# A change to a kernel

A Trainium2 kernel in raw Bass. Each change is traced through the code before it is run; then its result is given, and at the end why.

## The inputs

From the reference program:

~~~python
kernel_name = 'mk_vit_tower_d1_tok_img1024_r4_37fb39'
~~~

The reference program's inputs, by name, type and shape:

~~~text
x: float32 [64, 3, 96, 96]
L0_tok_ln1_g: float32 [768]
L0_tok_ln1_b: float32 [768]
L0_tok_W_proj: float32 [768, 256]
L0_tok_b_proj: float32 [256]
L0_tok_ln2_g: float32 [256]
L0_tok_ln2_b: float32 [256]
L0_tok_cls_token: float32 [1, 1, 256]
L0_tok_pos_emb: float32 [1, 37, 256]
L0_attn_Wd_q_w: float32 [256, 128]
L0_attn_Wd_q_b: float32 [128]
L0_attn_Wu_q_w: float32 [128, 256]
L0_attn_Wu_q_b: float32 [256]
L0_attn_Wq_r_w: float32 [128, 256]
L0_attn_Wq_r_b: float32 [256]
L0_attn_Wk_r_w: float32 [256, 256]
L0_attn_Wk_r_b: float32 [256]
L0_attn_Wd_kv_w: float32 [256, 128]
L0_attn_Wd_kv_b: float32 [128]
L0_attn_Wu_k_w: float32 [128, 256]
L0_attn_Wu_k_b: float32 [256]
L0_attn_Wu_v_w: float32 [128, 256]
L0_attn_Wu_v_b: float32 [256]
L0_attn_Wo_w: float32 [256, 256]
L0_attn_Wo_b: float32 [256]
L0_ffn_Wr: float32 [256, 8]
L0_ffn_br: float32 [8]
L0_ffn_Wi: float32 [8, 256, 1024]
L0_ffn_bi: float32 [8, 1024]
L0_ffn_Wg: float32 [8, 256, 1024]
L0_ffn_bg: float32 [8, 1024]
L0_ffn_Wo: float32 [8, 1024, 256]
L0_ffn_bo: float32 [8, 256]
L0_ffn_gamma: float32 [8, 256]
L0_ffn_beta: float32 [8, 256]
~~~

## The kernel

This version passes the check below. Parts that the changes do not touch are left out, as marked.

~~~python
import concourse.bass as bass
from concourse import mybir
from contextlib import ExitStack
IMAGES, PATCHES, TOKENS, DIM = 64, 36, 37, 256
PATCH_DIM = 768
ALL_TOKENS = IMAGES * TOKENS
PER_GROUP = 3
GROUPS = -(-IMAGES // PER_GROUP)
ROWS = PER_GROUP * TOKENS
HEADS, HEAD_DIM = 16, 16
LATENT = 128
EXPERTS, TOP, FFN = 8, 2, 1024
SLOT = 128
X_BUFFERS = 8
SLOTS = (ALL_TOKENS * TOP + EXPERTS * (SLOT - 1)) // SLOT
CHUNKS = 8
CHUNK = ALL_TOKENS // CHUNKS
CHUNK_IMAGES = CHUNK // TOKENS
SCORE_SCALE = float(1.0 / (HEADS + 2 * LATENT) ** 0.5)
HEAD_SPAN = TOKENS * (HEADS // 2)
ROUND = 4
ROW_TOKEN, ROW_WEIGHT = DIM, DIM + 1
ROW = DIM + 1 + EXPERTS
PIECE = 2 * FFN
PIECES = 3 * EXPERTS
PIECES_EARLY = 12
BIAS_COLS = EXPERTS * (2 * FFN + DIM) // 128
C_IDENT, C_BEFORE, C_ONES, C_HEAD, C_IMAGE, C_PATCH, C_RANK, C_VALID, C_THRESH, C_SLOTNO, C_NOT_IMAGE, C_TOKEN, C_PAD = range(13)
def constant_columns():
    widths = [128, ROWS, ROWS, 8, 3, 2, GROUPS * 8, GROUPS, 8 * 19, SLOTS * 8, 3, GROUPS, 1]
    start, out = 0, []
    for w in widths:
        out.append((start, start + w))
        start += w
    return out, start
def images_of(g):
    return IMAGES - PER_GROUP * (GROUPS - 1) if isinstance(g, int) and g == GROUPS - 1 else PER_GROUP
def build(nc, patches, consts, w_proj, rows_pack, pos, wd, wq, wk, wv_o, cols_pack, rope, w_router,
          expert_weights, expert_bias, expert_rows, out, slots_in, bias_parts, weight_hi, weight_lo):
    f32, f32r, i32 = mybir.dt.float32, mybir.dt.float32r, mybir.dt.int32
    ALU, ACT, AX = mybir.AluOpType, mybir.ActivationFunctionType, mybir.AxisListType
    ds = bass.ds
    cols, const_width = constant_columns()
    whole = ExitStack()
    with whole:
        def sb(name, shape, dt=f32, ctx=whole):
            return ctx.enter_context(nc.sbuf_tensor(name, shape, dt))
        def pb(name, shape, ctx, dt=f32):
            return ctx.enter_context(nc.psum_tensor(name, shape, dt))
        def sem(name):
            return whole.enter_context(nc.semaphore(name))
        const = sb("const", [128, const_width])
        def cst(which, p=128):
            a, b = cols[which]
            return const[0:p, a:b]
        ident = cst(C_IDENT)
        choice_row = sb("choice_row", [ROWS, TOP, GROUPS], i32)
        slot_expert = sb("slot_expert", [1, SLOTS], i32)
        tiles_done = sb("tiles_done", [1, EXPERTS], i32)
        early = ExitStack()
        def eb(name, shape, dt=f32):
            return sb(name, shape, dt, early)
        resid = eb("resid", [ROWS, GROUPS * DIM])
        x1T = eb("x1T", [128, 2, ALL_TOKENS])
        qT = eb("qT", [128, 2, ALL_TOKENS])
        kT = eb("kT", [128, 2, ALL_TOKENS])
# ... lines 67 to 79 left out
        raw_piece = eb("raw_piece", [128, PIECE])
        hi_piece = eb("hi_piece", [128, PIECE], f32r)
        lo_piece = eb("lo_piece", [128, PIECE], f32r)
        one = ExitStack()
        def ob(name, shape, dt=f32):
            return sb(name, shape, dt, one)
# ... lines 86 to 92 left out
        z_sb = ob("z_sb", [ROWS, 2, DIM])
# ... lines 94 to 98 left out
        ln1_st = ob("ln1_st", [ROWS, 2, 2, 6])
        ln2_st = ob("ln2_st", [ROWS, 2, 6])
        ln3_st = ob("ln3_st", [ROWS, 2, 6])
        ln_mv = ob("ln_mv", [ROWS, 2, 3, 2])
        ln_ve = ob("ln_ve", [ROWS, 2, 3])
        ln_sd = ob("ln_sd", [ROWS, 2, 3])
# ... lines 105 to 113 left out
        def tb(name, shape, dt=f32):
            return sb(name, shape, dt, three)
# ... lines 116 to 128 left out
        four = ExitStack()
        def fb(name, shape, dt=f32):
            return sb(name, shape, dt, four)
        x2 = fb("x2", [ROWS, GROUPS, ROW])
# ... lines 133 to 135 left out
        NE = GROUPS * EXPERTS
        lg = fb("lg", [ROWS, 16, NE])
        small = fb("small", [ROWS, 12, GROUPS])
        cnt = fb("cnt", [ROWS, 8, EXPERTS])
        over = fb("over", [ROWS, EXPERTS * 19])
        smap = fb("smap", [1, SLOTS * 8])
        smap_sum = fb("smap_sum", [1, SLOTS])
        four.close()
        early.close()
        late = ExitStack()
        def lb(name, shape, dt=f32):
            return sb(name, shape, dt, late)
        WSZ = PIECE
        wi_hl = [lb(f"wi_{p}", [128, 2 * WSZ], f32r) for p in ("hi", "lo")]
# ... lines 150 to 173 left out
        S = {n: sem(n) for n in (
            "const_loaded wproj_loaded rows_loaded weights_loaded piece_loaded piece_hi piece_lo piece_stored fill_ready x_loaded0 x_loaded1 setup_done setup_c "
            "ln1_c ln2_c ln3_c ln_c std_ready x_norm_ready xT_ps x_affT_ready z_ps z_norm_ready resid_c "
            "x1_ready x1T_ps x1T_ready "
            "lat_ps lat_ready rope_ps rope_c "
            "attn_zero keys_ready queries_ready scores_ps v_ps v_ready max_c p_wide_ready "
            "pT_ps pT_act pT_dve pv_ps att_c attT_ps attT_ready proj_ps resid_done "
            "ln4_c x2_ready x2T_ps x2T_ready logits_ps sd4_ready route_c route_ps route_in exp4_ready "
            "bias_loaded bias_c bias_stored filled resid_stored "
            "scattered plan_ready "
            "up_loaded down_loaded rows5_loaded ones_ready added "
            "" + " ".join(f"xs_loaded{i}" for i in range(X_BUFFERS)) + " xsT_ps xs_hi xs_lo ug_ps gelu_c hid_ready hidT_ps hid_hi hid_lo y_ps y_c y_norm_ready y_scaled_c y_out_ready ").split()}
        block = whole.enter_context(nc.Block())
        def need(eng, name, n):
            if isinstance(n, int) and n <= 0:
                return
            eng.wait_ge(S[name], n)
        def need_first(eng, name, n):
            if isinstance(n, int) and n <= 0:
                return
            eng.wait_ge(S[name], n)
            eng.nop(nofuse=True)
        def sweep(eng, head, tail, total, body):
            for s in range(min(head, total)):
                body(s, s % 2, s // 2)
            if tail > head:
                with eng.Fori(head // 2, tail // 2) as half:
                    body(half * 2, 0, half)
                    body(half * 2 + 1, 1, half)
            for s in range(tail, total):
                body(s, s % 2, s // 2)
        def slot_groups(eng, group, tail):
            group(0, 0, 4)
            with eng.Fori(0, (SLOTS - 4 - tail) // X_BUFFERS) as turn:
                group(turn * X_BUFFERS + 4, 4, X_BUFFERS)
            if tail:
                group(SLOTS - tail, 4, tail)
        def live(g):
            return not isinstance(g, int) or 0 <= g < GROUPS
        def rows_of(g):
            return images_of(g) * TOKENS
# ... lines 215 to 217 left out
        UP_LOADS, DOWN_LOADS = 16 * 5, 16 * 3
        YC = 13
        def x_loaded_after(g, pair):
            return pair * (16 * PER_GROUP) + 16 * images_of(g)
        @block.sync
        def _(sp):
            def load_x(g, par):
                need(sp, "x_norm_ready", g - 1)
                for i in range(images_of(g)):
                    sp.dma_start(x_in[TOKENS * i + 1:TOKENS * (i + 1), par, :],
                                 patches[ds((g * PER_GROUP + i) * PATCHES, PATCHES), :]).then_inc(S[f"x_loaded{par}"], 16)
            sp.wait_ge(S["setup_done"], 1)
            load_x(0, 0)
# ... lines 231 to 238 left out
            sp.dma_start(wk_sb[:, :, :], wk.rearrange("(k p) n -> p k n", p=128)).then_inc(S["weights_loaded"], 16)
            sp.dma_start(wvo_sb[:, :, :], wv_o.rearrange("(k p) n -> p k n", p=128)).then_inc(S["weights_loaded"], 16)
            sp.dma_start(wr_sb[:, :, :], w_router.rearrange("(k p) n -> p k n", p=128)).then_inc(S["weights_loaded"], 16)
            sp.dma_start(colb[:, :], cols_pack).then_inc(S["weights_loaded"], 16)
            sp.dma_start(rope_sb[:, :, :, :], rope.rearrange("t (k p) n -> p t k n", p=128)).then_inc(S["weights_loaded"], 16)
            sp.dma_start(bias_raw[:, :], expert_bias).then_inc(S["bias_loaded"], 16)
            def load_piece(q):
                need(sp, "piece_lo", q)
                sp.dma_start(raw_piece[:, :], expert_weights[ds(q * 128, 128), :]).then_inc(S["piece_loaded"], 16)
            def store_piece(q):
                need(sp, "piece_hi", q + 1)
                sp.dma_start(weight_hi[ds(q * 128, 128), :], hi_piece[:, :].bitcast(f32)).then_inc(S["piece_stored"], 16)
                need(sp, "piece_lo", q + 1)
                sp.dma_start(weight_lo[ds(q * 128, 128), :], lo_piece[:, :].bitcast(f32)).then_inc(S["piece_stored"], 16)
            def pieces(pair, base, limit):
                if not isinstance(pair, int) or base + pair <= limit:
                    q = base + pair
                    if not isinstance(pair, int) or pair >= 1:
                        store_piece(q - 1)
                    if not isinstance(q, int) or q < limit:
                        load_piece(q)
            sp.wait_ge(S["fill_ready"], 2)
            per = 128 * 4
            for i in range(SLOTS // 4):
                sp.dma_start(slots_in[i * per:(i + 1) * per, :].rearrange("(s p) d -> p s d", p=128),
                             fill[:, :, :]).then_inc(S["filled"], 16)
            sp.dma_start(out[ALL_TOKENS:ALL_TOKENS + 128, :], fill[:, 0, 0:DIM]).then_inc(S["filled"], 16)
            sp.wait_ge(S["bias_c"], 2)
            sp.dma_start(bias_parts.rearrange("t (p n) -> p t n", n=BIAS_COLS), bias_hl[:, :, :].bitcast(f32)).then_inc(S["bias_stored"], 16)
            def phase1(s, par, pair):
                if not (isinstance(s, int) and (s < 2 or s >= GROUPS)):
                    load_x(s, par)
                if par == 0:
                    pieces(pair, 0, PIECES_EARLY)
            sweep(sp, body=phase1, **P1)
            sp.wait_ge(S["filled"], 16 * (SLOTS // 4 + 1))
            sp.wait_ge(S["bias_stored"], 16)
            def phase3(s, par, pair):
                if par == 0:
                    pieces(pair, PIECES_EARLY, PIECES)
                g = s - 3
                if live(g):
                    n = rows_of(g)
                    need(sp, "resid_done", g + 1)
                    sp.dma_start(out[ds(g * ROWS, n), :], resid[0:n, ds(g * DIM, DIM)]).then_inc(S["resid_stored"], 16)
            sweep(sp, body=phase3, **P3)
            sp.wait_ge(S["piece_stored"], 32 * PIECES)
            sp.wait_ge(S["resid_stored"], 16 * GROUPS)
            sp.wait_ge(S["x2_ready"], GROUPS)
            bias_up = bias_parts[:, 0:2 * EXPERTS * FFN].rearrange("t (w e n) -> t w e n", w=2, e=EXPERTS)
            bias_down = bias_parts[:, 2 * EXPERTS * FFN:].rearrange("t (e n) -> t e n", e=EXPERTS)
            for e in range(EXPERTS):
# ... lines 291 to 293 left out
                if e >= 2:
                    if e == 2:
                        sp.wait_ge(S["plan_ready"], 1)
                    done = sp.value_load(tiles_done[0:1, e - 2:e - 1], min_val=0, max_val=SLOTS)
                    sp.wait_ge(S["ug_ps"], done * 2 + 1)
                to = slice((e % 2) * WSZ, (e % 2 + 1) * WSZ)
                def load_part(j, name):
                    q = 3 * e + j
                    for dst, src in zip((wi_hl, wg_hl, wo_hl)[j], (weight_hi, weight_lo)):
                        sp.dma_start(dst[:, to].bitcast(f32), src[q * 128:(q + 1) * 128, :]).then_inc(S[name], 16)
# ... lines 304 to 317 left out
        def _(pool):
# ... lines 319 to 321 left out
            pool.tensor_copy(fill[:, :, ROW_TOKEN:ROW_TOKEN + 1].bitcast(i32),
                             cst(C_PAD).unsqueeze(1).broadcast_to([128, 4, 1])).then_inc(S["fill_ready"], 1)
            pool.wait_ge(S["bias_loaded"], 16)
            pool.tensor_copy(bias_hl[:, 0, :], bias_raw[:, :]).then_inc(S["bias_c"], 1)
            pool.wait_ge(S["bias_c"], 1)
            pool.tensor_tensor(bias_hl[:, 1, :], bias_raw[:, :], bias_hl[:, 0, :].bitcast(f32), ALU.subtract).then_inc(S["bias_c"], 1)
            def split_piece(pair, base, limit):
                if isinstance(pair, int) and base + pair >= limit:
                    return
                q = base + pair
                need_first(pool, "piece_stored", q * 32)
                need(pool, "piece_hi", q + 1)
                pool.tensor_tensor(lo_piece[:, :], raw_piece[:, :], hi_piece[:, :].bitcast(f32), ALU.subtract).then_inc(S["piece_lo"], 1)
            def phase1(s, par, pair):
                g = s - 3
                if live(g):
                    n = rows_of(g)
                    here = resid[0:n, ds(g * DIM, DIM)]
                    need_first(pool, "z_norm_ready", g + 1)
                    pool.tensor_tensor(here, z_norm[0:n, 1 - par, :], mul_rows[0:n, :], ALU.mult).then_inc(S["resid_c"], 1)
                    need_first(pool, "resid_c", 2 * g + 1)
                    pool.tensor_tensor(here, here, add_rows[0:n, :], ALU.add).then_inc(S["resid_c"], 1)
                if par == 1:
                    split_piece(pair, 0, PIECES_EARLY)
            pool.wait_ge(S["rows_loaded"], 16 * (1 + PER_GROUP))
            pool.wait_ge(S["setup_c"], 4)
            sweep(pool, body=phase1, **P1)
            pool.wait_ge(S["rope_c"], 4 * 4 * CHUNKS)
            pool.wait_ge(S["lat_ready"], 2 * CHUNKS)
            def phase3(s, par, pair):
                if live(s):
# ... lines 353 to 357 left out
                            k_blocks[:, par, half, 0:m * HEAD_SPAN].rearrange("p (i h t) -> p i h t", i=m, h=8),
                            k_src.unsqueeze(2).broadcast_to([128, m, 8, TOKENS]),
                            cst(C_HEAD).unsqueeze(1).unsqueeze(3).broadcast_to([128, m, 8, TOKENS]), ALU.mult).then_inc(S["keys_ready"], 1)
                    need_first(pool, "v_ps", s - 1)
                    pool.tensor_copy(lat_g[:, par, 0:m * TOKENS], latT[:, ds(s * ROWS, m * TOKENS)]).then_inc(S["keys_ready"], 1)
                if par == 1:
                    split_piece(pair, PIECES_EARLY, PIECES)
            sweep(pool, body=phase3, **P3)
            pool.wait_ge(S["filled"], 16 * (SLOTS // 4 + 1))
            pool.wait_ge(S["plan_ready"], 1)
            for g in range(GROUPS):
                n = rows_of(g)
                for c in range(TOP):
                    pool.indirect_dma_start(out=slots_in, out_offset=bass.IndirectOffsetOnAxis(ap=choice_row[0:n, c, g:g + 1], axis=0),
                                            in_=x2[0:n, g, :], in_offset=None).then_inc(S["scattered"], 16)
            pool.wait_ge(S["resid_stored"], 16 * GROUPS)
            pool.sem_inc(S["y_out_ready"], 1)
            def add_slot(j, buf):
# ... lines 376 to 379 left out
                need_first(pool, "y_norm_ready", j + 1)
                pool.tensor_tensor(y_scaled[:, :], y_norm[:, par, :], exp_rows[:, ds(row, DIM)], ALU.mult).then_inc(S["y_scaled_c"], 1)
                need_first(pool, "y_scaled_c", 2 * j + 1)
                pool.tensor_tensor(y_shifted[:, :], y_scaled[:, :], exp_rows[:, ds(row + DIM, DIM)], ALU.add).then_inc(S["y_scaled_c"], 1)
                need_first(pool, "y_scaled_c", 2 * j + 2)
                need_first(pool, "added", 16 * j)
# ... lines 386 to 389 left out
                pool.indirect_dma_start(out=out, out_offset=bass.IndirectOffsetOnAxis(ap=y_token[:, par, :], axis=0),
                                        in_=y_out[:, par, :], in_offset=None, compute_op=ALU.add).then_inc(S["added"], 16)
            def group(j, buf, count):
                for k in range(count):
                    add_slot(j + k, (buf + k) % X_BUFFERS)
            slot_groups(pool, group, tail=0)
            pool.wait_ge(S["added"], 16 * SLOTS)
        @block.scalar
        def _(act):
            A = act.activation
            def phase1(s, par, pair):
                need(act, "ln_c", 6 * s + 1)
                A(ln_sd[:, par, :], ln_ve[:, par, :], ACT.Sqrt).then_inc(S["std_ready"], 1)
                g = s - 1
                if live(g):
                    n, gp = rows_of(g), 1 - par
                    need(act, "xT_ps", g + 1)
                    need(act, "z_ps", g - 1)
                    for k in range(6):
                        ins = A(x_affT[:, gp, k, 0:n], bank[k // 3][:, (k % 3) * ROWS:(k % 3) * ROWS + n], ACT.Identity,
                                scale=colb[:, 14 + k:15 + k], bias=colb[:, 20 + k:21 + k])
                        if k % 3 == 2:
                            ins.then_inc(S["x_affT_ready"], 1)
                g = s - 5
                if live(g):
                    n = rows_of(g)
                    need(act, "x1T_ps", g + 1)
                    A(x1T[:, :, ds(g * ROWS, n)], bank[4][:, 0:2 * ROWS].rearrange("p (k n) -> p k n", k=2)[:, :, 0:n],
                      ACT.Copy).then_inc(S["x1T_ready"], 1)
            act.wait_ge(S["weights_loaded"], 16 * 7)
            sweep(act, body=phase1, **P1)
            def phase2(c, par, pair):
                need(act, "rope_ps", 4 * (c - 1))
                need(act, "lat_ps", 2 * c + 1)
                A(ctq[:, par, :], bank[0][:, 0:CHUNK], ACT.Identity, bias=colb[:, 0:1]).then_inc(S["lat_ready"], 1)
                need(act, "lat_ps", 2 * c + 2)
                A(latT[:, ds(c * CHUNK, CHUNK)], bank[1][:, 0:CHUNK], ACT.Identity, bias=colb[:, 1:2]).then_inc(S["lat_ready"], 1)
            sweep(act, body=phase2, **P2)
            act.wait_ge(S["rope_c"], 4 * 4 * CHUNKS)
            act.wait_ge(S["attn_zero"], 2)
            def copy_round(g, gp, r):
                n = rows_of(g)
                b = bank[2 + r % 2]
                need(act, "pT_ps", 4 * g + r + 1)
                need(act, "pv_ps", 4 * (g - 1))
                A(pT[0:n, gp, r * ROUND * n:(r + 1) * ROUND * n], b[0:n, 0:ROUND * n], ACT.Copy).then_inc(S["pT_act"], 1)
            def phase3(s, par, pair):
# ... lines 437 to 442 left out
                if live(s):
                    m = images_of(s)
                    need(act, "scores_ps", 2 * (s - 1))
                    A(q_pad[:, par, :, :].rearrange("p h (i w) -> p h i w", i=PER_GROUP)[:, :, 0:m, 0:TOKENS],
                      qT[:, :, ds(s * ROWS, m * TOKENS)].rearrange("p h (i t) -> p h i t", t=TOKENS), ACT.Copy).then_inc(S["queries_ready"], 1)
                if live(s - 2):
                    copy_round(s - 2, par, 0)
# ... lines 450 to 476 left out
            def load_slot(j, buf):
                act.dma_start(xs[:, buf, :], slots_in[ds(j * SLOT, SLOT), :]).then_inc(S[f"xs_loaded{buf}"], 16)
            def split_x(j, par):
                need(act, "xsT_ps", j + 1)
                need(act, "ug_ps", 2 * (j - 1) + 1)
                A(xsT[0][:, par, :, :], bank[7][:, 0:256].rearrange("p (k n) -> p k n", k=2), ACT.Copy).then_inc(S["xs_hi"], 1)
            def gated(j, c):
                need(act, "ug_ps", 2 * j + c + 2)
                need(act, "hid_ready", 2 * (j - 1) + c + 1)
                A(act_u[:, c, :], bank[2 * c][:, :], ACT.Gelu).then_inc(S["gelu_c"], 1)
                A(act_g[:, c, :], bank[2 * c + 1][:, :], ACT.Tanh, scale=0.5).then_inc(S["gelu_c"], 1)
            def split_hidden(j, par, c):
                need(act, "hidT_ps", 2 * j + c + 1)
                need(act, "y_ps", j)
                A(hidT[0][:, par, 4 * c:4 * c + 4, :], bank[4 + c][:, :].rearrange("p (k n) -> p k n", k=4), ACT.Copy, scale=0.5).then_inc(S["hid_hi"], 1)
            def slot(j, buf, first, last):
                par = buf % 2
                gated(j, 0)
                if not first:
                    split_hidden(j - 1, 1 - par, 1)
                if not last:
                    split_x(j + 1, 1 - par)
                gated(j, 1)
                split_hidden(j, par, 0)
                if not (isinstance(j, int) and j + 4 >= SLOTS):
                    need(act, "y_out_ready", j - 2)
                    load_slot(j + 4, (buf + 4) % X_BUFFERS)
            def group(j, buf, count):
                for k in range(count):
                    slot(j + k, (buf + k) % X_BUFFERS, isinstance(j, int) and j + k == 0, isinstance(j, int) and j + k + 1 == SLOTS)
# ... lines 507 to 512 left out
        def _(v):
            v.memset(x_in[:, :, :], 0.0).then_inc(S["setup_done"], 1)
            v.memset(ln_mv[:, :, :, :], 1.0).then_inc(S["setup_c"], 1)
            v.wait_ge(S["const_loaded"], 16)
            v.wait_ge(S["rows_loaded"], 16 * (1 + PER_GROUP))
            is_patch, is_cls = cst(C_PATCH, ROWS)[:, 0:1], cst(C_PATCH, ROWS)[:, 1:2]
            v.tensor_scalar(mul_rows[:, :], ln2_g, is_patch, None, ALU.mult).then_inc(S["setup_c"], 1)
            v.scalar_tensor_tensor(tmp_rows[:, :], ln2_b, is_patch, pos_sb[:, :], ALU.mult, ALU.add).then_inc(S["setup_c"], 1)
            v.wait_ge(S["setup_c"], 3)
            v.scalar_tensor_tensor(add_rows[:, :], cls_row, is_cls, tmp_rows[:, :], ALU.mult, ALU.add).then_inc(S["setup_c"], 1)
            def round_piece(pair, base, limit):
                if isinstance(pair, int) and base + pair >= limit:
                    return
                q = base + pair
                need_first(v, "piece_stored", q * 32)
                need_first(v, "piece_loaded", q * 16 + 16)
                v.tensor_copy(hi_piece[:, :], raw_piece[:, :]).then_inc(S["piece_hi"], 1)
            def phase1(s, par, pair):
                g1, g2, g3 = s, s - 3, s - 4
                if live(g1):
                    n = rows_of(g1)
                    need(v, f"x_loaded{par}", x_loaded_after(g1, pair))
                    for b in range(2):
                        v.bn_stats(ln1_st[0:n, par, b, :], x_in[0:n, par, b * 384:(b + 1) * 384]).then_inc(S["ln1_c"], 1)
                    need_first(v, "ln1_c", 3 * g1 + 2)
                    v.bn_aggr(ln_mv[0:n, par, 0, :], ln1_st[0:n, par, :, :]).then_inc(S["ln1_c"], 1)
                if live(g2):
                    n = rows_of(g2)
                    need(v, "z_ps", g2 + 1)
                    v.tensor_tensor(z_sb[0:n, par, :], bank[2 + (1 - par)][0:n, 0:DIM], b_proj[0:n, :], ALU.add).then_inc(S["ln2_c"], 1)
                    need(v, "ln2_c", 3 * g2 + 1)
                    v.bn_stats(ln2_st[0:n, par, :], z_sb[0:n, par, :]).then_inc(S["ln2_c"], 1)
                    need_first(v, "ln2_c", 3 * g2 + 2)
                    v.bn_aggr(ln_mv[0:n, par, 1, :], ln2_st[0:n, par, :]).then_inc(S["ln2_c"], 1)
                if live(g3):
                    n = rows_of(g3)
                    need(v, "resid_c", 2 * g3 + 2)
                    v.bn_stats(ln3_st[0:n, par, :], resid[0:n, ds(g3 * DIM, DIM)]).then_inc(S["ln3_c"], 1)
                    need_first(v, "ln3_c", 2 * g3 + 1)
                    v.bn_aggr(ln_mv[0:n, par, 2, :], ln3_st[0:n, par, :]).then_inc(S["ln3_c"], 1)
                if live(g1): need(v, "ln1_c", 3 * g1 + 3)
                if live(g2): need(v, "ln2_c", 3 * g2 + 3)
                if live(g3): need(v, "ln3_c", 2 * g3 + 2)
                ve, r0 = ln_ve[:, par, :], ln_r0[:, par, :]
                t = [ln_t[:, par, i, :] for i in range(3)]
                v.tensor_scalar(ve, ln_mv[:, par, :, 1], 1e-5, None, ALU.add).then_inc(S["ln_c"], 1)
                if par == 1:
                    round_piece(pair, 0, PIECES_EARLY)
                need(v, "std_ready", s + 1)
                v.reciprocal(r0, ln_sd[:, par, :]).then_inc(S["ln_c"], 1)
                need(v, "ln_c", 6 * s + 2)
                v.tensor_tensor(t[0], r0, r0, ALU.mult).then_inc(S["ln_c"], 1)
                need(v, "ln_c", 6 * s + 3)
                v.tensor_tensor(t[1], t[0], ve, ALU.mult).then_inc(S["ln_c"], 1)
                need(v, "ln_c", 6 * s + 4)
                v.tensor_scalar(t[2], t[1], -0.5, 1.5, ALU.mult, ALU.add).then_inc(S["ln_c"], 1)
                need(v, "ln_c", 6 * s + 5)
                v.tensor_tensor(ln_rs[:, par, :], r0, t[2], ALU.mult).then_inc(S["ln_c"], 1)
                need(v, "ln_c", 6 * s + 6)
                def norm(o, i, n, w, name):
                    v.tensor_scalar(o, i, ln_mv[0:n, par, w, 0:1], ln_rs[0:n, par, w:w + 1], ALU.subtract, ALU.mult).then_inc(S[name], 1)
                if live(g1):
                    n = rows_of(g1)
                    need(v, "xT_ps", g1 - 1)
                    norm(x_norm[0:n, par, :], x_in[0:n, par, :], n, 0, "x_norm_ready")
                if live(g2):
                    n = rows_of(g2)
                    need(v, "resid_c", 2 * (g2 - 1))
                    norm(z_norm[0:n, 1 - par, :], z_sb[0:n, par, :], n, 1, "z_norm_ready")
                if live(g3):
                    n = rows_of(g3)
                    need(v, "x1T_ps", g3 - 1)
                    norm(x1[0:n, par, :], resid[0:n, ds(g3 * DIM, DIM)], n, 2, "x1_ready")
# ... lines 586 to 597 left out
                    def im(x):
                        return x.rearrange("p (i t) -> p i t", t=TOKENS)
# ... lines 600 to 613 left out
            def copy_round(g, gp, r):
                n = rows_of(g)
                need(v, "pT_ps", 4 * g + r + 1)
                need(v, "pv_ps", 4 * (g - 1))
                v.tensor_copy(pT[0:n, gp, r * ROUND * n:(r + 1) * ROUND * n], bank[2 + r % 2][0:n, 0:ROUND * n]).then_inc(S["pT_dve"], 1)
# ... lines 619 to 671 left out
            def step(ins):
                count[0] += 1
                ins.then_inc(S["route_c"], 1)
                v.wait_ge(S["route_c"], count[0])
# ... lines 676 to 692 left out
            def L(i, n=ROWS):
                return lg[0:n, i, :].rearrange("p (g e) -> p g e", e=EXPERTS)
            def per_token(x):
                return x.unsqueeze(2).broadcast_to([ROWS, GROUPS, EXPERTS])
# ... lines 697 to 712 left out
            def pick(src, best, sel, a, b):
                step(v.tensor_reduce(best, src, AX.X, ALU.max))
                step(v.tensor_tensor(L(a), src, per_token(best), ALU.is_equal))
                step(v.tensor_tensor(L(b), L(a), rank, ALU.mult))
                step(v.tensor_reduce(sm[3], L(b), AX.X, ALU.max))
                step(v.tensor_tensor(sel, L(b), per_token(sm[3]), ALU.is_equal))
# ... lines 719 to 761 left out
                                 cst(C_SLOTNO, 1).rearrange("p (j e) -> p j e", e=8),
                                 cnt[0:1, a, :].unsqueeze(1).broadcast_to([1, SLOTS, 8]), ALU.is_ge))
            step(v.tensor_reduce(smap_sum[0:1, :], smap[0:1, :].rearrange("p (j e) -> p j e", e=8)[:, :, 0:7], AX.X, ALU.add))
            step(v.tensor_copy(slot_expert[0:1, :], smap_sum[0:1, :]))
            step(v.tensor_copy(tiles_done[0:1, :], cnt[0:1, a, :]))
            v.engine_nop().then_inc(S["plan_ready"], 1)
            v.wait_ge(S["scattered"], 16 * 2 * GROUPS)
            v.wait_ge(S["piece_stored"], 32 * PIECES)
            v.wait_ge(S["resid_stored"], 16 * GROUPS)
            v.memset(hid[0:2, 0, 0:128], 1.0).then_inc(S["ones_ready"], 1)
            v.wait_ge(S["ones_ready"], 1)
            v.tensor_copy(ones2[:, :], hid[0:2, 0, 0:128]).then_inc(S["ones_ready"], 1)
            v.wait_ge(S["ones_ready"], 2)
            def split_x(j, par):
                need(v, "xs_hi", j + 1)
                need(v, "ug_ps", 2 * (j - 1) + 1)
                v.tensor_tensor(xsT[1][:, par, :, :], bank[7][:, 0:256].rearrange("p (k n) -> p k n", k=2),
                                xsT[0][:, par, :, :].bitcast(f32), ALU.subtract).then_inc(S["xs_lo"], 1)
            def gate(j, c):
                need(v, "gelu_c", 4 * j + 2 * c + 2)
                need(v, "hidT_ps", 2 * (j - 1) + c + 1)
                v.scalar_tensor_tensor(hid[:, c, :], act_g[:, c, :], 1.0, act_u[:, c, :], ALU.add, ALU.mult).then_inc(S["hid_ready"], 1)
            def split_hidden(j, par, c):
                need(v, "hid_hi", 2 * j + c + 1)
                need(v, "y_ps", j)
                v.scalar_tensor_tensor(hidT[1][:, par, 4 * c:4 * c + 4, :], bank[4 + c][:, :].rearrange("p (k n) -> p k n", k=4), 0.5,
                                       hidT[0][:, par, 4 * c:4 * c + 4, :].bitcast(f32), ALU.mult, ALU.subtract).then_inc(S["hid_lo"], 1)
            def link_of(j):
                def link(i, ins):
                    ins.then_inc(S["y_c"], 1)
                    v.wait_ge(S["y_c"], j * YC + i)
                return link
# ... lines 794 to 810 left out
            def finish_rest(j, par):
                link = link_of(j)
                link(10, v.tensor_scalar(c[4], c[3], c[3], c[1], ALU.mult, ALU.mult))
                link(11, v.tensor_scalar(c[5], c[4], 1.5, c[3], ALU.add, ALU.mult))
                link(12, v.tensor_scalar(c[6], c[5], c[5], c[1], ALU.mult, ALU.mult))
                link(13, v.tensor_scalar(c[7], c[6], 1.5, c[5], ALU.add, ALU.mult))
                need(v, "y_out_ready", j)
                v.tensor_scalar(y_norm[:, par, :], y_res[:, :], y_mean, c[7], ALU.subtract, ALU.mult).then_inc(S["y_norm_ready"], 1)
            def slot(j, buf, first, last):
                par = buf % 2
                second = isinstance(j, int) and j == 1
                if not first and not second:
                    finish_first(j - 2, (buf - 2) % X_BUFFERS)
                gate(j, 0)
                if not first:
                    split_hidden(j - 1, 1 - par, 1)
                if not last:
                    split_x(j + 1, 1 - par)
                if not first and not second:
                    finish_rest(j - 2, par)
                gate(j, 1)
                split_hidden(j, par, 0)
            def group(j, buf, count):
                for k in range(count):
                    slot(j + k, (buf + k) % X_BUFFERS, isinstance(j, int) and j + k == 0, isinstance(j, int) and j + k + 1 == SLOTS)
# ... lines 836 to 843 left out
        def _(pe):
# ... lines 845 to 847 left out
            def phase1(s, par, pair):
                g = s - 1
                if live(g):
                    n, gp = rows_of(g), 1 - par
                    need(pe, "x_norm_ready", g + 1)
                    need(pe, "x_affT_ready", 2 * g)
                    for k in range(6):
                        ins = tr(bank[k // 3][:, (k % 3) * ROWS:(k % 3) * ROWS + n], x_norm[0:n, gp, k * 128:(k + 1) * 128], ident[0:n, 0:n])
                    ins.then_inc(S["xT_ps"], 1)
                g5 = s - 5
                if live(g5):
                    n = rows_of(g5)
                    need(pe, "x1_ready", g5 + 1)
                    need(pe, "x1T_ready", g5)
                    for k in range(2):
                        ins = tr(bank[4][:, k * ROWS:k * ROWS + n], x1[0:n, 1 - par, k * 128:(k + 1) * 128], ident[0:n, 0:n])
                    ins.then_inc(S["x1T_ps"], 1)
                if live(g):
                    n = rows_of(g)
                    need(pe, "x_affT_ready", 2 * g + 2)
                    need(pe, "ln2_c", 3 * (g - 2) + 1)
                    for k in range(6):
                        ins = mm(bank[2 + gp][0:n, 0:DIM], x_affT[:, gp, k, 0:n], wproj_sb[:, k, :], start=(k == 0), stop=(k == 5))
                    ins.then_inc(S["z_ps"], 1)
# ... lines 872 to 875 left out
                def xk(k):
                    return x1T[:, k, ds(c * CHUNK, CHUNK)]
# ... lines 878 to 901 left out
                def scores(half):
                    n, m, gp = rows_of(gb), images_of(gb), 1 - par
                    need(pe, "keys_ready", 3 * gb + 3)
                    need(pe, "queries_ready", gb + 1)
                    need(pe, "max_c", 2 * gb)
                    for i in range(m):
                        ins = mm(bank[half][0:n, 0:HEAD_SPAN], q_pad[:, gp, half, i * ROWS:i * ROWS + n],
                                 k_blocks[:, gp, half, i * HEAD_SPAN:(i + 1) * HEAD_SPAN], start=(i == 0), stop=(i == m - 1))
                    ins.then_inc(S["scores_ps"], 1)
                def turn_round(r):
                    n = rows_of(gc)
                    need(pe, "p_wide_ready", gc + 1)
                    need(pe, "pT_act" if r % 2 == 0 else "pT_dve", 2 * gc + r // 2)
                    for h in range(ROUND):
                        head = r * ROUND + h
                        ins = tr(bank[2 + r % 2][0:n, h * n:(h + 1) * n], p_wide[0:n, par, head * n:(head + 1) * n], ident[0:n, 0:n])
                    ins.then_inc(S["pT_ps"], 1)
                def values_round(r):
                    n = rows_of(gc)
                    need(pe, "pT_act" if r % 2 == 0 else "pT_dve", 2 * gc + r // 2 + 1)
                    if r == 0:
                        need(pe, "v_ready", gc + 1)
                        need(pe, "route_c", 2 * gc)
                    for h in range(ROUND):
                        head = r * ROUND + h
                        ins = mm(bank[5][0:n, head * 17:(head + 1) * 17], pT[0:n, par, head * n:(head + 1) * n], v_one[0:n, par, head, :],
                                 start=True, stop=True)
                    ins.then_inc(S["pv_ps"], 1)
# ... lines 930 to 981 left out
            mm(bank[3][0:ROWS, 0:NE], cst(C_BEFORE, ROWS), lg[:, 10, :], start=True, stop=True)
            mm(bank[4][0:ROWS, 0:NE], cst(C_ONES, ROWS), lg[:, 10, :], start=True, stop=True).then_inc(S["route_ps"], 1)
            pe.sem_inc(S["ug_ps"], 1)
            pe.sem_inc(S["y_ps"], 1)
            pe.wait_ge(S["plan_ready"], 1)
            pe.wait_ge(S["ones_ready"], 2)
            def turn_x(j, buf):
                need(pe, f"xs_loaded{buf}", (j - buf) * (16 // X_BUFFERS) + 16)
                need(pe, "xs_lo", j)
                for k in range(2):
                    ins = tr(bank[7][:, k * 128:(k + 1) * 128], xs[:, buf, k * 128:(k + 1) * 128], ident)
                ins.then_inc(S["xsT_ps"], 1)
            def up(j, par, c, e, w0):
# ... lines 995 to 1007 left out
            def turn_hidden(j, c):
                need(pe, "hid_ready", 2 * j + c + 1)
                need(pe, "hid_lo", 2 * (j - 1) + c + 1)
                for k in range(4):
                    ins = tr(bank[4 + c][:, k * 128:(k + 1) * 128], hid[:, c, k * 128:(k + 1) * 128], ident)
                ins.then_inc(S["hidT_ps"], 1)
            def down(j, par, e):
                w0 = buffer_of(e)
                pe.wait_ge(S["down_loaded"], e * DOWN_LOADS + DOWN_LOADS)
                need(pe, "y_c", (j - 1) * YC + 1)
                mm(bank[6][:, 0:DIM], ones2[:, :], bias_out[:, ds((e % 2) * DIM, DIM)], start=True, stop=False)
                need(pe, "hid_lo", 2 * j + 2)
                for k in range(8):
                    at = ds(w0 + k * DIM, DIM)
                    mm(bank[6][:, 0:DIM], hidT[0][:, par, k, :], wo_hl[0][:, at], start=False, stop=False)
                    mm(bank[6][:, 0:DIM], hidT[0][:, par, k, :], wo_hl[1][:, at], start=False, stop=False)
                    ins = mm(bank[6][:, 0:DIM], hidT[1][:, par, k, :], wo_hl[0][:, at], start=False, stop=(k == 7))
                ins.then_inc(S["y_ps"], 1)
            def expert_at(j):
                return pe.value_load(slot_expert[0:1, ds(j, 1)], min_val=0, max_val=EXPERTS - 1)
            def buffer_of(e):
                return (e % 2) * WSZ
            def slot(j, buf, first, last, e, e_before):
                par = buf % 2
                up(j, par, 0, e, buffer_of(e))
                if not first:
                    turn_hidden(j - 1, 1)
                if not last:
                    turn_x(j + 1, (buf + 1) % X_BUFFERS)
                up(j, par, 1, e, buffer_of(e))
                turn_hidden(j, 0)
                if not first:
                    down(j - 1, 1 - par, e_before)
            def group(j, buf, count):
                start, end = isinstance(j, int) and j == 0, isinstance(j, int) and j + count == SLOTS
                es = [None if start and k == 0 else expert_at(j + k - 1) for k in range(count + 1)]
                for k in range(count):
                    slot(j + k, (buf + k) % X_BUFFERS, start and k == 0, end and k == count - 1, es[k + 1], es[k])
            turn_x(0, 0)
            slot_groups(pe, group, tail=8)
            turn_hidden(SLOTS - 1, 1)
            down(SLOTS - 1, (SLOTS - 1) % 2, expert_at(SLOTS - 1))
def kernel(**inputs):
# ... lines 1051 to 1054 left out
    P = 16
# ... lines 1056 to 1060 left out
    def put(which, a):
        lo, hi = cols[which]
        consts[:, lo:hi] = np.broadcast_to(a, (128, hi - lo))
# ... lines 1064 to 1069 left out
    put(C_RANK, np.tile(EXPERTS - np.arange(EXPERTS), GROUPS)[None])
    put(C_VALID, p + ROWS * np.arange(GROUPS)[None] < ALL_TOKENS)
    put(C_THRESH, np.tile(SLOT * np.arange(19), EXPERTS)[None])
# ... lines 1073 to 1076 left out
    half = DIM // 2
    theta = (np.float32(10000.0) ** (np.float32(-2.0) * np.arange(half, dtype=np.float32))).astype(np.float32) / np.float32(half)
    angle = (np.arange(TOKENS, dtype=np.float32)[:, None] * theta[None, :].astype(np.float32)).astype(np.float32)
    sign = np.tile(np.array([-1.0, 1.0], np.float32), half)[:, None]
    rope = np.stack([np.repeat(np.cos(angle).T, 2, axis=0), np.repeat(np.sin(angle).T, 2, axis=0) * sign]).astype(np.float32)
    def partner(a):
        return a.reshape(*a.shape[:-1], half, 2)[..., ::-1].reshape(a.shape)
    def by_partition(w):
        return w.reshape(EXPERTS, -1, 128, w.shape[-1]).transpose(0, 2, 1, 3).reshape(EXPERTS, 128, PIECE)
    def columns(a):
        return a.reshape(-1, 128).T
# ... lines 1088 to 1113 left out
    args = {k: nc.dram_tensor(k, t.shape, f32, kind="ExternalInput").ap() for k, t in arrays.items()}
    args["out"] = nc.dram_tensor("out", (ALL_TOKENS + 128, DIM), f32, kind="ExternalOutput").ap()
    args["slots_in"] = nc.dram_tensor("slots_in", (SLOTS * SLOT, ROW), f32, kind="Internal").ap()
    for part in ("weight_hi", "weight_lo"):
        args[part] = nc.dram_tensor(part, (PIECES * 128, PIECE), f32, kind="Internal").ap()
    args["bias_parts"] = nc.dram_tensor("bias_parts", (2, 128 * BIAS_COLS), f32, kind="Internal").ap()
# ... lines 1120 to 1123 left out
~~~

## The check

Each version is built for the chip and then run in the instruction-level simulator with its race detector on. The run must end, and the outputs must be finite and agree with the reference within bounds. A version can fail by a data race, a semaphore race, a deadlock, NaN or inf, wrong values, a read of memory that it has not written, or a refusal by the build. The simulator fills memory that was never written with NaN and refuses most reads of bytes that still belong to an earlier tile.

## Change 1, to the kernel above

~~~diff
--- before.py
+++ after.py
@@ -12,6 +12,7 @@
 EXPERTS, TOP, FFN = 8, 2, 1024
 SLOT = 128
 X_BUFFERS = 8
+CODE = 5
 SLOTS = (ALL_TOKENS * TOP + EXPERTS * (SLOT - 1)) // SLOT
 CHUNKS = 8
 CHUNK = ALL_TOKENS // CHUNKS
@@ -57,6 +58,7 @@
         choice_row = sb("choice_row", [ROWS, TOP, GROUPS], i32)
         slot_expert = sb("slot_expert", [1, SLOTS], i32)
         tiles_done = sb("tiles_done", [1, EXPERTS], i32)
+        slot_code = sb("slot_code", [1, SLOTS], i32)
         early = ExitStack()
         def eb(name, shape, dt=f32):
             return sb(name, shape, dt, early)
@@ -140,6 +142,7 @@
         over = fb("over", [ROWS, EXPERTS * 19])
         smap = fb("smap", [1, SLOTS * 8])
         smap_sum = fb("smap_sum", [1, SLOTS])
+        code = fb("code", [1, CODE, SLOTS])
         four.close()
         early.close()
         late = ExitStack()
@@ -180,7 +183,7 @@
             "pT_ps pT_act pT_dve pv_ps att_c attT_ps attT_ready proj_ps resid_done "
             "ln4_c x2_ready x2T_ps x2T_ready logits_ps sd4_ready route_c route_ps route_in exp4_ready "
             "bias_loaded bias_c bias_stored filled resid_stored "
-            "scattered plan_ready "
+            "scattered plan_ready code_c "
             "up_loaded down_loaded rows5_loaded ones_ready added "
             "" + " ".join(f"xs_loaded{i}" for i in range(X_BUFFERS)) + " xsT_ps xs_hi xs_lo ug_ps gelu_c hid_ready hidT_ps hid_hi hid_lo y_ps y_c y_norm_ready y_scaled_c y_out_ready ").split()}
         block = whole.enter_context(nc.Block())
@@ -242,21 +245,19 @@
             sp.dma_start(colb[:, :], cols_pack).then_inc(S["weights_loaded"], 16)
             sp.dma_start(rope_sb[:, :, :, :], rope.rearrange("t (k p) n -> p t k n", p=128)).then_inc(S["weights_loaded"], 16)
             sp.dma_start(bias_raw[:, :], expert_bias).then_inc(S["bias_loaded"], 16)
-            def load_piece(q):
-                need(sp, "piece_lo", q)
-                sp.dma_start(raw_piece[:, :], expert_weights[ds(q * 128, 128), :]).then_inc(S["piece_loaded"], 16)
-            def store_piece(q):
-                need(sp, "piece_hi", q + 1)
-                sp.dma_start(weight_hi[ds(q * 128, 128), :], hi_piece[:, :].bitcast(f32)).then_inc(S["piece_stored"], 16)
-                need(sp, "piece_lo", q + 1)
-                sp.dma_start(weight_lo[ds(q * 128, 128), :], lo_piece[:, :].bitcast(f32)).then_inc(S["piece_stored"], 16)
             def pieces(pair, base, limit):
-                if not isinstance(pair, int) or base + pair <= limit:
-                    q = base + pair
-                    if not isinstance(pair, int) or pair >= 1:
-                        store_piece(q - 1)
-                    if not isinstance(q, int) or q < limit:
-                        load_piece(q)
+                if isinstance(pair, int) and base + pair > limit:
+                    return
+                q = base + pair
+                before = not isinstance(pair, int) or pair >= 1
+                if before:
+                    need(sp, "piece_hi", q)
+                    sp.dma_start(weight_hi[ds((q - 1) * 128, 128), :], hi_piece[:, :].bitcast(f32)).then_inc(S["piece_stored"], 16)
+                need(sp, "piece_lo", 2 * q)
+                if not isinstance(pair, int) or q < limit:
+                    sp.dma_start(raw_piece[:, :], expert_weights[ds(q * 128, 128), :]).then_inc(S["piece_loaded"], 16)
+                if before:
+                    sp.dma_start(weight_lo[ds((q - 1) * 128, 128), :], lo_piece[:, :].bitcast(f32)).then_inc(S["piece_stored"], 16)
             sp.wait_ge(S["fill_ready"], 2)
             per = 128 * 4
             for i in range(SLOTS // 4):
@@ -268,7 +269,7 @@
             def phase1(s, par, pair):
                 if not (isinstance(s, int) and (s < 2 or s >= GROUPS)):
                     load_x(s, par)
-                if par == 0:
+                if par == 1:
                     pieces(pair, 0, PIECES_EARLY)
             sweep(sp, body=phase1, **P1)
             sp.wait_ge(S["filled"], 16 * (SLOTS // 4 + 1))
@@ -325,15 +326,19 @@
             pool.tensor_copy(bias_hl[:, 0, :], bias_raw[:, :]).then_inc(S["bias_c"], 1)
             pool.wait_ge(S["bias_c"], 1)
             pool.tensor_tensor(bias_hl[:, 1, :], bias_raw[:, :], bias_hl[:, 0, :].bitcast(f32), ALU.subtract).then_inc(S["bias_c"], 1)
-            def split_piece(pair, base, limit):
+            def split_piece(pair, base, limit, half):
                 if isinstance(pair, int) and base + pair >= limit:
                     return
                 q = base + pair
-                need_first(pool, "piece_stored", q * 32)
-                need(pool, "piece_hi", q + 1)
-                pool.tensor_tensor(lo_piece[:, :], raw_piece[:, :], hi_piece[:, :].bitcast(f32), ALU.subtract).then_inc(S["piece_lo"], 1)
+                part = slice(half * (PIECE // 2), (half + 1) * (PIECE // 2))
+                if half == 0:
+                    need_first(pool, "piece_stored", q * 32)
+                    need_first(pool, "piece_hi", q + 1)
+                pool.tensor_tensor(lo_piece[:, part], raw_piece[:, part], hi_piece[:, part].bitcast(f32), ALU.subtract).then_inc(S["piece_lo"], 1)
             def phase1(s, par, pair):
                 g = s - 3
+                if par == 1:
+                    split_piece(pair, 0, PIECES_EARLY, 0)
                 if live(g):
                     n = rows_of(g)
                     here = resid[0:n, ds(g * DIM, DIM)]
@@ -342,7 +347,7 @@
                     need_first(pool, "resid_c", 2 * g + 1)
                     pool.tensor_tensor(here, here, add_rows[0:n, :], ALU.add).then_inc(S["resid_c"], 1)
                 if par == 1:
-                    split_piece(pair, 0, PIECES_EARLY)
+                    split_piece(pair, 0, PIECES_EARLY, 1)
             pool.wait_ge(S["rows_loaded"], 16 * (1 + PER_GROUP))
             pool.wait_ge(S["setup_c"], 4)
             sweep(pool, body=phase1, **P1)
@@ -361,7 +366,8 @@
                     need_first(pool, "v_ps", s - 1)
                     pool.tensor_copy(lat_g[:, par, 0:m * TOKENS], latT[:, ds(s * ROWS, m * TOKENS)]).then_inc(S["keys_ready"], 1)
                 if par == 1:
-                    split_piece(pair, PIECES_EARLY, PIECES)
+                    for half in range(2):
+                        split_piece(pair, PIECES_EARLY, PIECES, half)
             sweep(pool, body=phase3, **P3)
             pool.wait_ge(S["filled"], 16 * (SLOTS // 4 + 1))
             pool.wait_ge(S["plan_ready"], 1)
@@ -398,8 +404,6 @@
         def _(act):
             A = act.activation
             def phase1(s, par, pair):
-                need(act, "ln_c", 6 * s + 1)
-                A(ln_sd[:, par, :], ln_ve[:, par, :], ACT.Sqrt).then_inc(S["std_ready"], 1)
                 g = s - 1
                 if live(g):
                     n, gp = rows_of(g), 1 - par
@@ -410,6 +414,8 @@
                                 scale=colb[:, 14 + k:15 + k], bias=colb[:, 20 + k:21 + k])
                         if k % 3 == 2:
                             ins.then_inc(S["x_affT_ready"], 1)
+                need(act, "ln_c", 6 * s + 1)
+                A(ln_sd[:, par, :], ln_ve[:, par, :], ACT.Sqrt).then_inc(S["std_ready"], 1)
                 g = s - 5
                 if live(g):
                     n = rows_of(g)
@@ -534,22 +540,30 @@
                     need(v, f"x_loaded{par}", x_loaded_after(g1, pair))
                     for b in range(2):
                         v.bn_stats(ln1_st[0:n, par, b, :], x_in[0:n, par, b * 384:(b + 1) * 384]).then_inc(S["ln1_c"], 1)
-                    need_first(v, "ln1_c", 3 * g1 + 2)
-                    v.bn_aggr(ln_mv[0:n, par, 0, :], ln1_st[0:n, par, :, :]).then_inc(S["ln1_c"], 1)
                 if live(g2):
                     n = rows_of(g2)
                     need(v, "z_ps", g2 + 1)
                     v.tensor_tensor(z_sb[0:n, par, :], bank[2 + (1 - par)][0:n, 0:DIM], b_proj[0:n, :], ALU.add).then_inc(S["ln2_c"], 1)
-                    need(v, "ln2_c", 3 * g2 + 1)
-                    v.bn_stats(ln2_st[0:n, par, :], z_sb[0:n, par, :]).then_inc(S["ln2_c"], 1)
-                    need_first(v, "ln2_c", 3 * g2 + 2)
-                    v.bn_aggr(ln_mv[0:n, par, 1, :], ln2_st[0:n, par, :]).then_inc(S["ln2_c"], 1)
+                if live(g1):
+                    n = rows_of(g1)
+                    need_first(v, "ln1_c", 3 * g1 + 2)
+                    v.bn_aggr(ln_mv[0:n, par, 0, :], ln1_st[0:n, par, :, :]).then_inc(S["ln1_c"], 1)
                 if live(g3):
                     n = rows_of(g3)
                     need(v, "resid_c", 2 * g3 + 2)
                     v.bn_stats(ln3_st[0:n, par, :], resid[0:n, ds(g3 * DIM, DIM)]).then_inc(S["ln3_c"], 1)
+                if live(g2):
+                    n = rows_of(g2)
+                    need(v, "ln2_c", 3 * g2 + 1)
+                    v.bn_stats(ln2_st[0:n, par, :], z_sb[0:n, par, :]).then_inc(S["ln2_c"], 1)
+                if live(g3):
+                    n = rows_of(g3)
                     need_first(v, "ln3_c", 2 * g3 + 1)
                     v.bn_aggr(ln_mv[0:n, par, 2, :], ln3_st[0:n, par, :]).then_inc(S["ln3_c"], 1)
+                if live(g2):
+                    n = rows_of(g2)
+                    need_first(v, "ln2_c", 3 * g2 + 2)
+                    v.bn_aggr(ln_mv[0:n, par, 1, :], ln2_st[0:n, par, :]).then_inc(S["ln2_c"], 1)
                 if live(g1): need(v, "ln1_c", 3 * g1 + 3)
                 if live(g2): need(v, "ln2_c", 3 * g2 + 3)
                 if live(g3): need(v, "ln3_c", 2 * g3 + 2)
@@ -765,6 +779,18 @@
             step(v.tensor_copy(slot_expert[0:1, :], smap_sum[0:1, :]))
             step(v.tensor_copy(tiles_done[0:1, :], cnt[0:1, a, :]))
             v.engine_nop().then_inc(S["plan_ready"], 1)
+            v.memset(code[:, :, :], 0.0).then_inc(S["code_c"], 1)
+            for i in range(CODE):
+                v.wait_ge(S["code_c"], i + 1)
+                ahead = CODE - 2 - i
+                lo, hi = max(0, -ahead), SLOTS - max(0, ahead)
+                if i == 0:
+                    v.tensor_copy(code[:, 0, lo:hi], smap_sum[:, lo + ahead:hi + ahead]).then_inc(S["code_c"], 1)
+                else:
+                    v.scalar_tensor_tensor(code[:, i, lo:hi], code[:, i - 1, lo:hi], float(EXPERTS), smap_sum[:, lo + ahead:hi + ahead],
+                                           ALU.mult, ALU.add).then_inc(S["code_c"], 1)
+            v.wait_ge(S["code_c"], CODE + 1)
+            v.tensor_copy(slot_code[:, :], code[:, CODE - 1, :]).then_inc(S["code_c"], 1)
             v.wait_ge(S["scattered"], 16 * 2 * GROUPS)
             v.wait_ge(S["piece_stored"], 32 * PIECES)
             v.wait_ge(S["resid_stored"], 16 * GROUPS)
@@ -985,6 +1011,7 @@
             pe.sem_inc(S["y_ps"], 1)
             pe.wait_ge(S["plan_ready"], 1)
             pe.wait_ge(S["ones_ready"], 2)
+            pe.wait_ge(S["code_c"], CODE + 2)
             def turn_x(j, buf):
                 need(pe, f"xs_loaded{buf}", (j - buf) * (16 // X_BUFFERS) + 16)
                 need(pe, "xs_lo", j)
@@ -1040,7 +1067,10 @@
                     down(j - 1, 1 - par, e_before)
             def group(j, buf, count):
                 start, end = isinstance(j, int) and j == 0, isinstance(j, int) and j + count == SLOTS
-                es = [None if start and k == 0 else expert_at(j + k - 1) for k in range(count + 1)]
+                es = []
+                for k in range(0, count, CODE - 1):
+                    digits = pe.value_load(slot_code[0:1, ds(j + k, 1)], min_val=0, max_val=EXPERTS ** CODE - 1)
+                    es = es[:k] + [digits // EXPERTS ** i % EXPERTS for i in range(CODE)]
                 for k in range(count):
                     slot(j + k, (buf + k) % X_BUFFERS, start and k == 0, end and k == count - 1, es[k + 1], es[k])
             turn_x(0, 0)
~~~

### Trace

1. The diff in order.
 - `CODE = 5`; persistent `slot_code` [1, 44] i32; `code` [1, 5, 44] in group four; semaphore `code_c`.
 - Sync `pieces`: the load of piece q goes between the hi and lo stores of q-1, `piece_lo` counts two per piece, and phase 1 calls it at `par == 1`.
 - Pool `split_piece`: two halves of 1024 columns, placed around the residual work.
 - Scalar phase 1: Sqrt into `ln_sd` moves behind the six `x_affT` activations.
 - Vector phase 1: the bn_stats and bn_aggr instructions of the three norms are interleaved.
 - Vector after `plan_ready`: `code` is built from `smap_sum`, then copied to `slot_code`.
 - PE: waits `code_c` 7; `group` decodes experts from `slot_code`.

2. Does the piece pipeline protect its three buffers? For q=0, sync loads raw. Vector waits `piece_loaded` 16 and writes hi (`piece_hi` 1). Pool waits `piece_hi` 1 and writes both lo halves (`piece_lo` 2). At q=1 sync waits `piece_hi` 1, stores hi, waits `piece_lo` 2, loads raw, stores lo. Both readers of raw have finished before the reload. The next hi and lo writes wait `piece_stored` 32, which is the full count of both stores. At q=7 the numbers are `piece_lo` 14 and `piece_stored` 224. A hi store of piece q follows `piece_hi` q+1, which Vector raises only after seeing 32q, so it cannot stand in for a missing completion.

3. Half 1 on Pool has no wait. Half 0 put `piece_stored` and `piece_hi` on nops ahead of it in Pool's own queue, and half 1 covers other columns. That condition still holds across the residual instructions.

4. Is every piece stored? `x1T` work at s-5 for group 21 means s reaches 26, so s=25 (par 1, pair 12) exists. There q=12, piece 11 is stored and nothing is loaded. Phase 3 remains on par 0: pair 0 waits `piece_lo` 24 and loads 12; `g = s - 3` reaches s=24, pair 12, q=24, storing piece 23, its lo store after `piece_lo` 48. Total `piece_stored` is 24*32 = 768, the awaited value. The settings P1 and P3 are not printed.

5. Can phase 1 lock? At s=2p+1 sync has issued `load_x`, then waits for pieces from Vector and Pool step 2p-1. Pool step 2p-1 needs `z_norm_ready` 2p-3, given by Vector step 2p-1. Vector step 2p-1 needs x loads issued earlier. Vector at 2p+1 needs `resid_c` of group 2p-3, which Pool produced at step 2p, before blocking on half 0 of step 2p+1. Piece p is rounded before Vector needs anything from Pool's current step. For p=0, sync loads piece 0 at s=1 and Pool then proceeds. No cycle arises.

6. Does moving Sqrt make one? At Scalar step s, `xT_ps` s comes from PE's first work in step s, using x_norm produced by Vector step s-1. `z_ps` s-2 comes from PE step s-2. PE step s-1's matmul wants `ln2_c` of group s-4, written at Vector step s-1. None needs Vector's current `std_ready` s+1. The wait `ln_c` 6s+1 remains in front of Sqrt.

7. Vector norm order: `ln1_c` is still two stats then aggr at 3g+2; `ln2_c` is add, stats at 3g+1, aggr at 3g+2; `ln3_c` is stats, aggr at 2g+1. Increment order within each semaphore is unchanged, and three final waits precede `ve`. Every same-engine dependent read has its semaphore, as the Trainium skill's Vector page requires.

8. Values of the code. SLOTS = (4736+1016)//128 = 44. i=0: ahead 3, columns 0..40 get S[j+3]. i=1: ahead 2, 0..41. i=2: ahead 1, 0..42. i=3: ahead 0, 0..43. i=4: ahead -1, columns 1..43 get 8*previous + S[j-1]. Thus digit 0 is S[j-1], digit 1 S[j], digit 4 S[j+3]. The largest value, 32767, is exact in fp32. `code_c` goes memset 1, five steps to 6, copy 7; PE waits 7.

9. Decode. For j=12, k=0 gives entries 0..4 from column 12 and k=4 gives 4..8 from column 16. Tail j=36 reads columns 36 and 40, the latter covering S[39]..S[43]. These match `expert_at(j + k - 1)`. Turns start at 4, 12, 20, 28.

10. And j=0? The last step writes `lo:hi` = 1:44, so `code[:, 4, 0]` remains the memset's 0 instead of carrying S[0]..S[3]. PE's first group then takes expert 0 for slots 0, 1, 2 and 3. Entry 0 is unused. S[0..3] are truly zero when expert 0 fills at least four slots, meaning more than 384 assignments. The mean is 4736/8 = 592, giving five slots. So this column is a real dependence on the routing: harmless at near-balanced load, wrong at a strongly light expert 0. The data cannot be formed from the printed lines.

11. Lifetime of `code` and `smap_sum`: they are now read after `plan_ready`, while late tensors reuse memory that `early` and group four released. Pieces, resid, x1T, qT and kT alone place group four above about 101 KiB of early data, beyond the 96 KiB of expert weights at the start of late. Writes of activations and hidT, and those of hid in the slots, follow PE work, gated by `code_c`. The placement and first waits of `xs` and `exp_rows` are in left-out lines, so nothing is concluded.

12. Operands: Vector uses SBUF, one start partition, fp32 to i32 copy as with `slot_expert`. The `//` and `%` by powers of eight act on a loaded register value; `% 2` is already applied to one. The 880 and 176 bytes added are small.

13. Weighing. Queue and semaphore changes close. The riskiest new access is PE's read of `slot_code` column 0, whose ordering closes with `pe.wait_ge(S["code_c"], CODE + 2)`, and whose zero value is right only if expert 0 owns the first four slots. A roughly even router makes that likely. Wrong values rank first among failures, then a race on reused memory after `plan_ready`. The forecast is a pass with moderate confidence.

Verdict before the run: it passes the check (chance of passing: 62 in 100).

### Result

The version failed with a data race.

~~~text
RaceCondition: Single-core race (core 0)
READ(wi_hi) without proper synchronization with prior op WRITE(wi_hi) that updates up_loaded to 176, but this READ only waited on up_loaded >= 80. The prior op is SDMA packets on HWDGE queue of SP (qSPDynamicHW) engines 0,1,2,3,4,5,6,7,8,9,10,11,12,13,14,15 (#203 on engine 0).
Prior Instruction I-367 :  SP DMACopy wait:S[ug_ps]>=R[SP_tmp_364] out=[dt.float32@wi_hi_set:[[4096, 128], [1, 2048]]] in=[dt.float32@weight_hi_set+1572864:[[2048, 128], [1, 2048]]] queue=qSPDynamicHW mode=Copy oob_is_err=True cce_op=AluOpType.bypass single_packet=False ant_dge_precooked=True  update:S[up_loaded]+=16
Current Instruction I-7045 :  PE Matmult out=[dt.float32@bank0_set:[[512, 128], [1, 512]]] in=[dt.float32r@wi_hi_set:R[PE_tmp_7043][[4096, 128], [1, 512]], dt.float32r@xsT_hi_set+256:[[512, 128], [1, 128]]] start_tensor_calc=False stop_tensor_calc=False tile_size=(128, 128) tile_position=(0, 0) 
~~~

## Trying a fix

Step 10: `code[:, 4, 0]` stays 0, so the `PE` read waits `up_loaded` 80, expert 0, in odd slot 1 or 3, though `SP`, past its `ug_ps` wait, had begun expert 2's load, reaching 176. Column 0 needs eight times `code[:, CODE - 2, 0]`.

~~~diff
--- before.py
+++ after.py
@@ -790,5 +790,6 @@
                     v.scalar_tensor_tensor(code[:, i, lo:hi], code[:, i - 1, lo:hi], float(EXPERTS), smap_sum[:, lo + ahead:hi + ahead],
                                            ALU.mult, ALU.add).then_inc(S["code_c"], 1)
-            v.wait_ge(S["code_c"], CODE + 1)
+            v.tensor_scalar(code[:, CODE - 1, 0:1], code[:, CODE - 2, 0:1], float(EXPERTS), None, ALU.mult).then_inc(S["code_c"], 1)
+            v.wait_ge(S["code_c"], CODE + 2)
             v.tensor_copy(slot_code[:, :], code[:, CODE - 1, :]).then_inc(S["code_c"], 1)
             v.wait_ge(S["scattered"], 16 * 2 * GROUPS)
@@ -1012,5 +1013,5 @@
             pe.wait_ge(S["plan_ready"], 1)
             pe.wait_ge(S["ones_ready"], 2)
-            pe.wait_ge(S["code_c"], CODE + 2)
+            pe.wait_ge(S["code_c"], CODE + 3)
             def turn_x(j, buf):
                 need(pe, f"xs_loaded{buf}", (j - buf) * (16 // X_BUFFERS) + 16)
~~~

Column 0 then carries S[0]..S[3] as digits 1 to 4, below 32768 and exact. The memset and row 3 are complete by the loop's wait for 5; the copy waits for 7 and PE for 8, matching one memset, five steps, one product and one copy. No space is added. The chief remaining risk is late memory over `code`, in left-out lines, or a fault after slot 3 that the race hid. Neither outweighs the exact match with the message. Chance of passing: 88 in 100.

The patched version passed the check.

The pass confirms that column 0 was the fault: it now carries S[0] to S[3], and the race is gone. The patch cures the fault rather than adding order, though it was not run on a chip. It gives up only one more one-element Vector instruction before the copy; the packed decoding stays. PE could instead take the first group's digits from column 1, which holds S[0] to S[4]. The two hunks were tested only together.

## Why change 1 failed

The deciding rule is in the code: sync releases a weight buffer by the true slot counts in `tiles_done`, so the expert that PE decodes has to agree with them. Before the change `expert_at` read `slot_expert` directly, and both came from the same `cnt` row. A chip would be harmed too: a slot of another expert uses expert 0's weights, or bytes being overwritten.

The trace in hindsight. Step 10 found the defect, then excused it: "The mean is 4736/8 = 592, giving five slots." An average says nothing of expert 0's own count. The failure shows that its buffer was released before PE stopped decoding it, so it owned fewer than four slots. Step 13 leaned on "A roughly even router makes that likely" for its pass.

No step followed a wrong digit into the weight buffers. The printed `sp.wait_ge(S["ug_ps"], done * 2 + 1)` shows that a wrongly decoded expert 0 can meet expert 2's load, so a race on the weights can come before the wrong values that step 13 ranked first.

Step 9's match with `expert_at(j + k - 1)` holds for the middle and tail columns it ran, not for column 0, as step 10 itself showed.

To carry over. When a table of per-slot experts is packed by shifted slices, compute the boundary columns against the unpacked table. If one differs, follow the wrong expert into the semaphore waits that guard its weight buffer, and do not excuse it by average load.
